# A change to a kernel

A Trainium2 kernel in Tile. Each change is traced through the code before it is run; then its result is given, and at the end why.

## The inputs

From the reference program:

~~~python
kernel_name = 'mk_seq_preln_d4_jaxref_r8_f404c4'
~~~

The reference program's inputs, by name, type and shape:

~~~text
L0_attn_x: float32 [8, 512, 128]
L0_attn_Wq: float32 [128, 128]
L0_attn_gq: float32 [128]
L0_attn_bq: float32 [128]
L0_attn_Wk: float32 [128, 128]
L0_attn_gk: float32 [128]
L0_attn_bk: float32 [128]
L0_attn_Wv: float32 [128, 128]
L0_attn_gv: float32 [128]
L0_attn_bv: float32 [128]
L0_attn_Wp: float32 [128, 128]
L0_attn_bp: float32 [128]
L0_ffn_Wm: float32 [128, 128]
L0_ffn_bm: float32 [128]
L0_ffn_expert_emb: float32 [16, 16]
L0_ffn_W1: float32 [16, 16, 64]
L0_ffn_b1: float32 [16, 64]
L0_ffn_W2: float32 [16, 64, 16]
L0_ffn_b2: float32 [16, 16]
L0_ffn_Wo: float32 [128, 128]
L0_ffn_bo: float32 [128]
L1_attn_w_qkv: float32 [384, 128]
L1_attn_w_out: float32 [128, 128]
L1_ffn_index_b: int32 [256]
L1_ffn_index_t: int32 [256]
L1_ffn_sw1: float32 [64, 128]
L1_ffn_sb1: float32 [64]
L1_ffn_sw2: float32 [64, 128]
L1_ffn_sb2: float32 [64]
L1_ffn_sw3: float32 [128, 64]
L1_ffn_sb3: float32 [128]
L1_ffn_s_ln_g: float32 [64]
L1_ffn_s_ln_b: float32 [64]
L1_ffn_sg_w: float32 [1, 128]
L1_ffn_sg_b: float32 [1]
L1_ffn_eg_w: float32 [8, 128]
L1_ffn_eg_b: float32 [8]
L1_ffn_exp_bias: float32 [8]
L1_ffn_ew1: float32 [8, 64, 128]
L1_ffn_eb1: float32 [8, 64]
L1_ffn_ew2: float32 [8, 64, 128]
L1_ffn_eb2: float32 [8, 64]
L1_ffn_ew3: float32 [8, 128, 64]
L1_ffn_eb3: float32 [8, 128]
L1_ffn_sel_ln_g: float32 [64]
L1_ffn_sel_ln_b: float32 [64]
L2_attn_q_w: float32 [16, 64, 128]
L2_attn_q_b: float32 [16, 1, 64]
L2_attn_k_w: float32 [16, 64, 128]
L2_attn_k_b: float32 [16, 1, 64]
L2_attn_v_w: float32 [16, 64, 128]
L2_attn_v_b: float32 [16, 1, 64]
L2_attn_l_w: float32 [128, 1024]
L2_attn_l_b: float32 [1, 128]
L2_ffn_expert_weights: float32 [1024, 2]
L2_ffn_expert_indices: int32 [1024, 2]
L2_ffn_w1_A: float32 [512, 128]
L2_ffn_w1_B: float32 [512, 512]
L2_ffn_w2_A: float32 [512, 512]
L2_ffn_w2_B: float32 [512, 128]
L3_attn_W1: float32 [128, 128]
L3_attn_W2: float32 [128, 128]
L3_attn_bias: float32 [128]
L3_attn_embeddings_table: float32 [21, 128]
L3_ffn_w_gate: float32 [352, 128]
L3_ffn_w_up: float32 [352, 128]
L3_ffn_w_down: float32 [128, 352]
~~~

## The kernel

This version passes the check below. Parts that the changes do not touch are left out, as marked.

~~~python
from contextlib import ExitStack, contextmanager
import numpy as np
import concourse.bacc as bacc
import concourse.bass as bass
import concourse.tile as tile
from concourse import mybir
from concourse.bass_utils import run_bass_kernel_spmd
F32 = mybir.dt.float32
I32 = mybir.dt.int32
U32 = mybir.dt.uint32
AF = mybir.ActivationFunctionType
ALU = mybir.AluOpType
AX = mybir.AxisListType
P = 128
D = 128
NB = 8
TB = 512
J = TB // P
NT = NB * J
EPS = 1e-5
def _constants():
    p = np.arange(P)
# ... lines 23 to 50 stand in the diff
        "wv": w["L0_attn_Wv"].T,
        "wp": w["L0_attn_Wp"].T,
        "gamma": np.stack([w["L0_attn_gq"], w["L0_attn_gk"], w["L0_attn_gv"]], 1),
        "beta": np.stack([w["L0_attn_bq"], w["L0_attn_bk"], w["L0_attn_bv"]], 1),
    }
    blobs["f0"] = {
        "wm": w["L0_ffn_Wm"],
        "bm": w["L0_ffn_bm"][:, None],
        "emb": np.tile(w["L0_ffn_expert_emb"], (8, 1)),
        "w1": np.tile(w["L0_ffn_W1"].transpose(1, 0, 2).reshape(16, 1024), (8, 1)),
        "b1": np.tile(w["L0_ffn_b1"].T, (2, 1)),
        "w2": np.tile(w["L0_ffn_W2"].transpose(1, 0, 2).reshape(64, 256), (2, 1)),
        "b2": np.tile(w["L0_ffn_b2"], (8, 1)),
        "wo": w["L0_ffn_Wo"],
    }
    pad = np.zeros((64, D), np.float32)
# ... lines 67 to 79 left out
    blobs["a2"] = {
        "q": w["L2_attn_q_w"].reshape(1024, D).T,
        "k": w["L2_attn_k_w"].reshape(1024, D).T,
        "v": w["L2_attn_v_w"].reshape(1024, D).T,
        "qb": w["L2_attn_q_b"].reshape(8, P).T,
        "kb": w["L2_attn_k_b"].reshape(8, P).T,
        "l": _rows(w["L2_attn_l_w"].T),
    }
    blobs["f2"] = {
        "w1a": w["L2_ffn_w1_A"].T,
# ... lines 90 to 102 stand in the diff
    }
    blobs["rows"] = {
        "sb12": np.concatenate([w["L1_ffn_sb1"], w["L1_ffn_sb2"]])[None, :],
        "gates": np.concatenate([w["L1_ffn_eg_b"], w["L1_ffn_sg_b"]])[None, :],
        "eb1": w["L1_ffn_eb1"].reshape(1, 512),
        "eb2": w["L1_ffn_eb2"].reshape(1, 512),
    }
    blobs["bc"] = {
# ... lines 111 to 122 left out
    for blob, parts in blobs.items():
        at, spans[blob] = 0, {}
# ... lines 125 to 129 left out
def body(ctx, tc, dram, spans, x_in, ib, it, ic, ei, out):
    nc = tc.nc
    const = ctx.enter_context(tc.tile_pool(name="const", bufs=1))
    resid = ctx.enter_context(tc.tile_pool(name="resid", bufs=1))
    stat = ctx.enter_context(tc.tile_pool(name="stat", bufs=3))
    norm = ctx.enter_context(tc.tile_pool(name="norm", bufs=2))
    banks = {}
    @contextmanager
    def psum(tags):
        with tc.tile_pool(name="psum", bufs=1, space=bass.MemoryType.PSUM) as pool:
            banks.update(pool=pool, tags=tags)
            yield
    def bank2():
        return banks["pool"].tile([P, 2, TB], F32, tag="two", name="ps2", bufs=banks["tags"]["two"])
    def bank3():
# ... lines 145 to 177 stand in the diff
    half = const.tile([P, 64], F32, tag="half", name="half")
    nc.vector.memset(half, -0.5)
    turn = [0]
    def evacuate(dst, src):
        turn[0] ^= 1
        if turn[0]:
            nc.scalar.copy(dst, src)
        else:
            nc.vector.tensor_copy(dst, src)
    def rstd_(t, var):
        nc.gpsimd.tensor_scalar(t, var, EPS, None, ALU.add)
        nc.gpsimd.tensor_tensor(t, t, half[:, : t.shape[-1]], ALU.pow)
    def normed(b, bias=None):
        s6 = stat.tile([P, J, 6], F32, tag="s6", name="s6")
        mv = stat.tile([P, J, 2], F32, tag="mv", name="mv")
        rs = stat.tile([P, J], F32, tag="rs", name="rs")
# ... lines 194 to 198 left out
        xn = norm.tile([P, J, D], F32, tag="xn", name="xn")
# ... lines 200 to 208 left out
    def ln_block(b, xt=None, bias=None):
        xn = normed(b, bias)
        ps = bank()
        for j in range(J):
            nc.tensor.transpose(ps[:, j * P : (j + 1) * P], xn[:, j, :], ident)
        if xt is None:
            xt = norm.tile([P, TB], F32, tag="xt", name="xt")
        evacuate(xt, ps)
        return xn, xt
    def mm(out_, lhs, rhs, start=True, stop=True):
        nc.tensor.matmul(out_, lhs, rhs, start=start, stop=stop)
    def by_token(terms, bias, width=D, tiles=J):
        ps = bank()
        pv = ps[:, : tiles * width].rearrange("p (j n) -> p j n", j=tiles)
        n = len(terms)
        for j in range(tiles):
            for i, (lhs, rhs) in enumerate(terms):
                last = bias is None and j == tiles - 1 and i == n - 1
                mm(pv[:, j, :], lhs(j), rhs, start=(j == 0 and i == 0), stop=last)
        if bias is not None:
            mm(pv, ones, bias.unsqueeze(1).to_broadcast([1, tiles, width]), start=False, stop=True)
        return pv
    def add_to_residual(b, pv):
        nc.vector.tensor_tensor(x[b], x[b], pv, ALU.add)
    def cols(t, j):
        return t[:, j * P : (j + 1) * P]
    def l0_attn():
        with tc.tile_pool(name="a0", bufs=2) as wp, tc.tile_pool(name="a0h", bufs=1) as hp:
# ... lines 237 to 249 left out
            sc = hp.tile([P, 3], F32, tag="sc", name="sc")
# ... lines 251 to 285 left out
    def l0_ffn():
        with ExitStack() as st:
            once = st.enter_context(tc.tile_pool(name="f0c", bufs=1))
            gp = tc.tile_pool(name="f0g", bufs=2)
            w1 = once.tile([P, 16, 2, 64], F32, tag="w1", name="w1")
            w2 = once.tile([P, 16, 2, 16], F32, tag="w2", name="w2")
# ... lines 292 to 316 left out
            acc = once.tile([P, NB, TB], F32, tag="acc", name="acc")
# ... lines 318 to 322 left out
            def route(b, wp):
# ... lines 324 to 359 left out
                two = bank2()
                for j in range(J):
                    nc.tensor.transpose(cols(two[:, 0, :], j), both_f[:, j, :], ident)
                g = wp.tile([P, TB], F32, tag="g", name="g")
                evacuate(g, two[:, 0, :])
                nc.sync.dma_start(gates[b], g)
                mm(two[:, 1, :], b2_f, g)
                evacuate(acc[:, b, :], two[:, 1, :])
            with psum({"two": 3, "one": 2}), gp as wp:
                for b in range(NB):
                    route(b, wp)
# ... lines 371 to 382 stand in the diff
                hm = wp.tile([P, 4, TB], F32, tag="hm", name="hm", bufs=3)
                p1, p3 = bank("first"), bank3()
                for i in (1, 2, 3, 0):
                    r = slice(32 * i, 32 * (i + 1))
                    mm(
                        p3[:, i - 1, :] if i else p1,
                        w1[r, e, :, :].rearrange("p a i -> p (a i)"),
                        h[r, b, :],
                    )
                bias = f0["b1"][:, e : e + 1]
# ... lines 393 to 395 left out
            def second_half(b, e, hm, gs):
                po = bank()
                for i in range(4):
                    mm(
                        po[32 * i : 32 * (i + 1), :],
                        w2[:, e, :, :].rearrange("p a o -> p (a o)"),
                        hm[:, i, :],
                    )
                pr = wp.tile([P, TB], F32, tag="pr", name="pr")
                nc.vector.tensor_tensor(pr, po, gs, ALU.mult)
                nc.gpsimd.tensor_tensor(acc[:, b, :], acc[:, b, :], pr, ALU.add)
            def finish(b):
                terms = [(lambda j: acc[:, b, j * P : (j + 1) * P], f0["wo"])]
                add_to_residual(b, by_token(terms, None))
            units = [(b, e) for b in range(NB) for e in range(16)]
# ... lines 411 to 419 stand in the diff
                    if n < len(units):
                        hms[n] = first_half(*units[n])
                    if n < 2:
# ... lines 423 to 431 stand in the diff
    def l1_attn():
        with tc.tile_pool(name="a1", bufs=2) as wp:
            def feature_map(dst, src, shape):
                ex = wp.tile(shape, F32, tag=f"ex{len(shape)}", name="ex")
                re = wp.tile(shape, F32, tag=f"re{len(shape)}", name="re")
                nc.scalar.activation(ex, src, AF.Exp)
                nc.scalar.activation(re, src, AF.Relu)
                nc.vector.scalar_tensor_tensor(dst, ex, 1.0, re, ALU.min, ALU.add)
            for b in range(NB):
                _, xt = ln_block(b)
# ... lines 442 to 474 left out
    def l1_ffn():
        with ExitStack() as st:
# ... lines 477 to 495 left out
            def gated(dst, xt, tiles):
                pv = by_token([(lambda j: cols(xt, j), l1["sw12"])], rows["sb12"], tiles=tiles)
                s = wp.tile([P, J, 64], F32, tag="silu", name="silu")
                nc.scalar.activation(s[:, :tiles, :], pv[:, :, :64], AF.Silu)
                nc.vector.tensor_tensor(dst, s[:, :tiles, :], pv[:, :, 64:], ALU.mult)
# ... lines 501 to 516 left out
            one = once.tile([P, 2, 8], F32, tag="one", name="one")
# ... lines 518 to 537 left out
                at = wp.tile([P, 8], U32, tag="at", name="at")
# ... lines 539 to 631 left out
            for b in range(NB):
# ... lines 633 to 643 left out
                pc = by_token([(lambda j, m=m: cols(put[:, m, :], j), val[:, m, :]) for m in range(2)], None)
                for j in range(J):
                    t = b * J + j
                    for src, by in ((pv, rest), (pc, inv)):
                        nc.vector.scalar_tensor_tensor(
                            x[b][:, j, :],
                            src[:, j, :],
                            by[:, t : t + 1],
                            x[b][:, j, :],
# ... lines 653 to 674 stand in the diff
                    pq, pk = bank(), bank()
                    mm(pq, cols(a2["q"], cc), xts[b])
                    mm(pk, cols(a2["k"], cc), xts[b])
                    q = wp.tile([P, TB], F32, tag="q", name="q", bufs=3)
                    k = wp.tile([P, TB], F32, tag="k", name="k", bufs=3)
                    nc.scalar.activation(q, pq, AF.Identity, bias=qb[:, cc : cc + 1], scale=0.125)
# ... lines 681 to 718 stand in the diff
            def context(n):
                ex, sm, vs = exs.pop(n)
                ps = bank("c")
                for kt in range(J):
                    for i in range(2):
# ... lines 724 to 730 stand in the diff
                ct = wp.tile([P, TB], F32, tag="ct", name="ct")
                nc.scalar.copy(ct, ps)
                return ct
            def output(n, ct):
                b, cc = divmod(n, 8)
                if cc == 0:
                    outs[b] = bank("o")
                for j in range(J):
                    mm(
                        cols(outs[b], j),
                        cols(ct, j),
                        cols(a2["l"], cc),
                        start=(cc == 0 and j == 0),
                        stop=(cc == 7 and j == J - 1),
# ... lines 745 to 967 stand in the diff
    arrays["x"] = np.ascontiguousarray(w["L0_attn_x"].reshape(NT * P, D))
    arrays["ib"] = np.ascontiguousarray(w["L1_ffn_index_b"].reshape(1, 256))
    arrays["it"] = np.ascontiguousarray(w["L1_ffn_index_t"].reshape(1, 256))
    by_row = np.stack([w["L1_ffn_index_b"], w["L1_ffn_index_t"]]).reshape(2, 2, P)
    arrays["ic"] = np.ascontiguousarray(by_row.transpose(2, 0, 1))
    arrays["ei"] = np.ascontiguousarray(
        w["L2_ffn_expert_indices"].reshape(8, P, 2).transpose(1, 0, 2)
    )
# ... lines 976 to 988 left out
~~~

## The check

Each version is built for the chip and then run in the instruction-level simulator with its race detector on. The run must end, and the outputs must be finite and agree with the reference within bounds. A version can fail by a data race, a semaphore race, a deadlock, NaN or inf, wrong values, a read of memory that it has not written, or a refusal by the build. The simulator fills memory that was never written with NaN and refuses most reads of bytes that still belong to an earlier tile. Tile gives a tile its slot at its first write; tiles of one tag take their slots in the order in which the code first writes them, while other ready work may be reordered; a deadlock over slots is found when the kernel is built.

## Change 1, to the kernel above

~~~diff
--- before.py
+++ after.py
@@ -23,28 +23,25 @@
     ident = np.eye(P)
     mask8 = p[:, None] // 8 == p[None, :] // 8
     mask16 = p[:, None] // 16 == p[None, :] // 16
-    expand = np.zeros((P, 4, P))
-    for e in range(8):
-        expand[e, e // 2, (e % 2) * 64 : (e % 2 + 1) * 64] = 1.0
     parts = {
         "ident": ident,
         "mask8": mask8,
         "mask16": mask16,
-        "eq16": p[:, None] % 16 == np.arange(16)[None, :],
         "half16": (p[:, None] // 16) % 2 == np.arange(2)[None, :],
         "half64": p[:, None] // 64 == np.arange(2)[None, :],
         "rank16": np.broadcast_to(16.0 - np.arange(16), (P, 16)),
         "iota512": np.broadcast_to(np.arange(512), (P, 512)),
         "iota8": np.broadcast_to(np.arange(8), (P, 8)),
         "token": np.arange(NT)[None, :] * P + p[:, None],
-        "expand": expand.reshape(P, 4 * P),
     }
     return {k: np.asarray(v, np.float32) for k, v in parts.items()}
 def _rows(a, chunk=P):
     k = a.shape[0] // chunk
     return a.reshape(k, chunk, a.shape[1]).transpose(1, 0, 2).reshape(chunk, k * a.shape[1])
 def _layout(w):
-    blobs = {"c": _constants()}
+    parts = _constants()
+    late = ("ident", "iota8")
+    blobs = {"c": {k: parts.pop(k) for k in late}, "ce": parts}
     blobs["a0"] = {
         "wq": w["L0_attn_Wq"].T,
         "wk": w["L0_attn_Wk"].T,
@@ -90,13 +87,15 @@
         "w1b": _rows(w["L2_ffn_w1_B"]),
         "w2a": _rows(w["L2_ffn_w2_A"].T),
         "w2b": _rows(w["L2_ffn_w2_B"]),
-        "ew": w["L2_ffn_expert_weights"].reshape(8, P, 2).transpose(1, 0, 2).reshape(P, 16),
     }
     pad3 = np.zeros((32, D), np.float32)
     blobs["l3"] = {
         "w1": w["L3_attn_W1"],
         "w2": w["L3_attn_W2"],
         "taps": w["L3_attn_embeddings_table"].T,
+    }
+    blobs["l3w"] = {
+        "ew": w["L2_ffn_expert_weights"].reshape(8, P, 2).transpose(1, 0, 2).reshape(P, 16),
         "gate": _rows(np.concatenate([w["L3_ffn_w_gate"], pad3], 0)),
         "up": _rows(np.concatenate([w["L3_ffn_w_up"], pad3], 0)),
         "down": w["L3_ffn_w_down"],
@@ -145,33 +144,37 @@
         return banks["pool"].tile([P, 3, TB], F32, tag="three", name="ps3", bufs=banks["tags"]["three"])
     def bank(tag="one"):
         return banks["pool"].tile([P, TB], F32, tag=tag, name="ps1", bufs=banks["tags"][tag])
-    def load(blob, engine):
+    early = ExitStack()
+    first = early.enter_context(tc.tile_pool(name="first", bufs=1))
+    def load(blob, engine, pool=const):
         rows, cols = dram[blob].shape
-        t = const.tile([rows, cols], F32, tag=f"blob_{blob}", name=f"blob_{blob}")
+        t = pool.tile([rows, cols], F32, tag=f"blob_{blob}", name=f"blob_{blob}")
         engine.dma_start(t, dram[blob])
         return {k: t[:, lo:hi] for k, (lo, hi) in spans[blob].items()}
     x = [resid.tile([P, J, D], F32, tag=f"x{b}", name=f"x{b}") for b in range(NB)]
     c = load("c", nc.scalar)
+    c.update(load("ce", nc.scalar, first))
     for b in range(NB):
         nc.sync.dma_start(x[b], x_in[b * TB : (b + 1) * TB, :].rearrange("(j p) d -> p j d", p=P))
-    a0 = load("a0", nc.scalar)
-    rows = load("rows", nc.scalar)
+    a0 = load("a0", nc.scalar, first)
+    rows = load("rows", nc.scalar, first)
     n_bc = dram["bc"].shape[1]
     bc_t = const.tile([P, n_bc], F32, tag="blob_bc", name="blob_bc")
     nc.sync.dma_start(bc_t, dram["bc"].partition_broadcast(P))
     bc = {k: bc_t[:, lo:hi] for k, (lo, hi) in spans["bc"].items()}
-    f0 = load("f0", nc.scalar)
-    l1 = load("l1", nc.sync)
-    idx_bc = const.tile([P, 2, 256], I32, tag="idx_bc", name="idx_bc")
-    idx_col = const.tile([P, 2, 2], I32, tag="idx_col", name="idx_col")
+    f0 = load("f0", nc.scalar, first)
+    l1 = load("l1", nc.sync, first)
+    idx_bc = first.tile([P, 2, 256], I32, tag="idx_bc", name="idx_bc")
+    idx_col = first.tile([P, 2, 2], I32, tag="idx_col", name="idx_col")
     for k, src in enumerate((ib, it)):
         nc.sync.dma_start(idx_bc[:, k, :], src.partition_broadcast(P))
     nc.sync.dma_start(idx_col, ic)
-    exp_i = const.tile([P, 8, 2], I32, tag="exp_i", name="exp_i")
+    exp_i = first.tile([P, 8, 2], I32, tag="exp_i", name="exp_i")
     nc.sync.dma_start(exp_i, ei)
+    l3 = load("l3", nc.sync)
+    l3w = load("l3w", nc.sync, first)
+    f2 = load("f2", nc.sync)
     a2 = load("a2", nc.sync)
-    f2 = load("f2", nc.sync)
-    l3 = load("l3", nc.sync)
     ident = c["ident"]
     ones = const.tile([1, P], F32, tag="ones", name="ones")
     nc.vector.memset(ones, 1.0)
@@ -371,12 +374,12 @@
             st.enter_context(psum({"three": 2, "first": 1, "one": 1}))
             wp = st.enter_context(tc.tile_pool(name="f0", bufs=2))
             def spread(b, k):
-                gs = wp.tile([P, 4, TB], F32, tag="gs", name="gs", bufs=4)
-                src = gates[b].rearrange("(h k e) t -> k h e t", h=8, k=4)[k]
+                gs = wp.tile([P, 2, TB], F32, tag="gs", name="gs", bufs=6)
+                src = gates[b].rearrange("(h k e) t -> k h e t", h=8, k=8)[k]
                 for hd in range(8):
                     nc.sync.dma_start(
                         gs[16 * hd : 16 * (hd + 1), :, :],
-                        src[hd].unsqueeze(0).to_broadcast([16, 4, TB]),
+                        src[hd].unsqueeze(0).to_broadcast([16, 2, TB]),
                     )
                 return gs
             def first_half(b, e):
@@ -411,9 +414,9 @@
             with tc.manual_schedule():
                 gs = {}
                 def fetch(n):
-                    if n < 4 * NB:
-                        gs[n] = spread(n // 4, n % 4)
-                for n in range(3):
+                    if n < 8 * NB:
+                        gs[n] = spread(n // 8, n % 8)
+                for n in range(5):
                     fetch(n)
                 hms = {}
                 for n in range(len(units) + 2):
@@ -423,9 +426,9 @@
                         continue
                     k = n - 2
                     b, e = units[k]
-                    if k % 4 == 0:
-                        fetch(k // 4 + 3)
-                    second_half(b, e, hms.pop(k), gs[k // 4][:, e % 4, :])
+                    if k % 2 == 0:
+                        fetch(k // 2 + 5)
+                    second_half(b, e, hms.pop(k), gs[k // 2][:, e % 2, :])
                     if e == 2 and b > 0:
                         finish(b - 1)
                 finish(NB - 1)
@@ -653,22 +656,145 @@
                             ALU.mult,
                             ALU.add,
                         )
-    def l2_attn():
-        with tc.tile_pool(name="a2", bufs=2) as wp:
+    I3 = 352
+    chunks = [(0, P), (1, P), (2, I3 - 2 * P)]
+    def fp4_scale(pool, src, blocks):
+        shape = [P, blocks, 16]
+        s3 = src.rearrange("p (n k) -> p n k", k=16)
+        sc = pool.tile([P, blocks], F32, tag=f"fsc{blocks}", name="fsc")
+        rc = pool.tile([P, blocks], F32, tag=f"frc{blocks}", name="frc")
+        a = pool.tile(shape, F32, tag=f"fa{blocks}", name="fa")
+        nc.vector.tensor_reduce(sc, s3, AX.X, ALU.max, apply_absolute_value=True)
+        nc.vector.tensor_scalar(sc, sc, 1.0 / 6.0, 1e-12, ALU.mult, ALU.max)
+        nc.vector.tensor_scalar(rc, sc, 1.0 + 2.0**-22, None, ALU.mult)
+        nc.vector.reciprocal(rc, rc)
+        nc.vector.tensor_tensor(a, s3, rc.unsqueeze(2).to_broadcast(shape), ALU.mult)
+        return sc, a
+    def fp4_round(pool, dst, sc, a, blocks):
+        shape = [P, blocks, 16]
+        m = pool.tile(shape, F32, tag=f"fm{blocks}", name="fm")
+        nc.vector.tensor_scalar(
+            m.bitcast(I32), a.bitcast(I32), 0x7F800000, None, ALU.bitwise_and
+        )
+        nc.vector.tensor_scalar(m, m, 1.0, 1.5 * 2.0**22, ALU.max, ALU.mult)
+        nc.vector.tensor_tensor(a, a, m, ALU.add)
+        nc.vector.tensor_tensor(a, a, m, ALU.subtract)
+        nc.gpsimd.tensor_tensor(
+            dst.rearrange("p (n k) -> p n k", k=16),
+            a,
+            sc.unsqueeze(2).to_broadcast(shape),
+            ALU.mult,
+        )
+    def late_weights():
+        wt = {}
+        with tc.tile_pool(name="lw", bufs=1) as wp:
+            for name in ("gate", "up"):
+                wq = wp.tile([P, 3 * D], F32, tag="wq", name="wq_" + name)
+                fp4_round(wp, wq, *fp4_scale(wp, l3w[name], 24), 24)
+                ps = bank()
+                for i, n in chunks:
+                    nc.tensor.transpose(ps[:, i * P : i * P + n], cols(wq, i)[:n], ident[:n, :n])
+                wt[name] = const.tile([P, I3], F32, tag="wt_" + name, name="wt_" + name)
+                evacuate(wt[name], ps[:, :I3])
+            wq = wp.tile([P, I3], F32, tag="wq", name="wq_down")
+            fp4_round(wp, wq, *fp4_scale(wp, l3w["down"], 22), 22)
+            ps = bank()
+            for i, n in chunks:
+                nc.tensor.transpose(ps[:n, i * P : (i + 1) * P], wq[:, i * P : i * P + n], ident)
+            wt["down"] = const.tile([P, 3, P], F32, tag="wd", name="wd")
+            evacuate(wt["down"][:, :2, :], ps[:, : 2 * P].rearrange("p (i n) -> p i n", i=2))
+            evacuate(wt["down"][:96, 2, :], ps[:96, 2 * P : 3 * P])
+            ef = wp.tile([P, 8, 2], F32, tag="ef", name="ef")
+            nc.vector.tensor_copy(ef, exp_i)
+            ew = l3w["ew"].rearrange("p (t k) -> p t k", t=8)
+            gk = wp.tile([P, 2, 8, 8], F32, tag="gk", name="gk")
+            for t in range(8):
+                for k in range(2):
+                    nc.vector.tensor_scalar(
+                        gk[:, k, t, :],
+                        c["iota8"],
+                        ef[:, t, k : k + 1],
+                        ew[:, t, k : k + 1],
+                        ALU.is_equal,
+                        ALU.mult,
+                    )
+            gate = wp.tile([P, 8, 8], F32, tag="gate", name="gate")
+            nc.vector.tensor_tensor(gate, gk[:, 0, :, :], gk[:, 1, :, :], ALU.add)
+            gates2 = tc.dram_tile([8, 2, TB], F32, name="gates2")
+            for b in range(2):
+                pg = bank()
+                for j in range(J):
+                    nc.tensor.transpose(pg[:8, j * P : (j + 1) * P], gate[:, b * J + j, :], ident)
+                gt = wp.tile([8, TB], F32, tag="gt", name="gt", bufs=2)
+                evacuate(gt, pg[:8, :])
+                nc.sync.dma_start(gates2[:, b, :], gt)
+        return wt, gates2
+    def late(wt, gates2):
+        with tc.tile_pool(name="a2", bufs=2) as wp, tc.tile_pool(name="l3", bufs=1) as lp:
+            N = NB * 8
             qb = wp.tile([P, 8], F32, tag="qb", name="qb", bufs=1)
-            nc.vector.tensor_scalar(qb, a2["qb"], 0.125, None, ALU.mult)
             xts, vs_, qks, exs, outs = {}, {}, {}, {}, {}
-            N = NB * 8
-            def norm_(b):
-                if b < NB:
-                    _, xts[b] = ln_block(b, bias="lb")
-                    vs_[b] = wp.tile([P, J, 1024], F32, tag="v", name="v")
-            def values(b, u):
-                if b < NB:
-                    j, s = u // 2, slice(u % 2 * TB, (u % 2 + 1) * TB)
+            steps = {}
+            def at(frame, hook, *fs):
+                steps.setdefault((frame, hook), []).extend(fs)
+            def hook(frame, kind):
+                for f in steps.pop((frame, kind), ()):
+                    f()
+            def norm_steps(b, dst, bias=None):
+                t = {}
+                def stats():
+                    s6 = stat.tile([P, J, 6], F32, tag="s6", name="s6")
+                    t["mv"] = mv = stat.tile([P, J, 2], F32, tag="mv", name="mv")
+                    t["rs"] = rs = stat.tile([P, J], F32, tag="rs", name="rs")
+                    for j in range(J):
+                        nc.vector.bn_stats(s6[:, j, :], x[b][:, j, :])
+                    for j in range(J):
+                        nc.vector.bn_aggr(mv[:, j, :], s6[:, j, :])
+                    rstd_(rs, mv[:, :, 1])
+                def scale():
+                    mv, rs = t["mv"], t["rs"]
+                    nb = stat.tile([P, J], F32, tag="nb", name="nb")
+                    t["xn"] = xn = norm.tile([P, J, D], F32, tag="xn", name="xn")
+                    nc.vector.scalar_tensor_tensor(nb, mv[:, :, 0], -1.0, rs, ALU.mult, ALU.mult)
+                    for j in range(J):
+                        nc.scalar.activation(
+                            xn[:, j, :],
+                            x[b][:, j, :],
+                            AF.Identity,
+                            bias=nb[:, j : j + 1],
+                            scale=rs[:, j : j + 1],
+                        )
+                    if bias is not None:
+                        nc.gpsimd.tensor_tensor(
+                            x[b], x[b], bc[bias].unsqueeze(1).to_broadcast([P, J, D]), ALU.add
+                        )
+                def turn_():
                     ps = bank()
-                    mm(ps, cols(xts[b], j), a2["v"][:, s])
-                    nc.vector.tensor_tensor(vs_[b][:, j, s], ps, bc["vb"][:, s], ALU.add)
+                    for j in range(J):
+                        nc.tensor.transpose(cols(ps, j), t["xn"][:, j, :], ident)
+                    nc.scalar.copy(dst(), ps)
+                return stats, scale, turn_, t
+            def new_xt(b):
+                def make():
+                    xts[b] = wp.tile([P, TB], F32, tag="xt", name="xt")
+                    return xts[b]
+                return make
+            def values(n):
+                if n < N:
+                    b, cc = divmod(n, 8)
+                    ps = bank()
+                    pv = ps.rearrange("p (j n) -> p j n", j=J)
+                    for j in range(J):
+                        mm(
+                            pv[:, j, :],
+                            cols(xts[b], j),
+                            cols(a2["v"], cc),
+                            start=(j == 0),
+                            stop=(j == J - 1),
+                        )
+                    vs_[n] = v = wp.tile([P, J, P], F32, tag="v", name="v")
+                    bias = cols(bc["vb"], cc).unsqueeze(1).to_broadcast([P, J, P])
+                    nc.vector.tensor_tensor(v, pv, bias, ALU.add)
             def queries(n):
                 if n < N:
                     b, cc = divmod(n, 8)
@@ -681,38 +807,36 @@
                     nc.vector.tensor_scalar(k, pk, a2["kb"][:, cc : cc + 1], None, ALU.add)
                     qks[n] = q, k
             def scores(n, half):
-                b, cc = divmod(n, 8)
                 q, k = qks[n]
                 if half == 0:
-                    ex = wp.tile([P, 2, J, TB], F32, tag="ex", name="ex")
+                    ex = {}
                     sm = wp.tile([P, J, 2], F32, tag="sm", name="sm")
                     vs = wp.tile([P, J, 2, 64], F32, tag="vs", name="vs")
                     exs[n] = ex, sm, vs
                 ex, sm, vs = exs[n]
-                tiles = slice(2 * half, 2 * half + 2)
                 for kt in (2 * half, 2 * half + 1):
                     ps = bank2()
                     for i in range(2):
                         r = slice(64 * i, 64 * (i + 1))
                         mm(ps[:, i, :], k[r, kt * P : (kt + 1) * P], q[r, :])
+                    ex[kt] = wp.tile([P, 2, TB], F32, tag="ex", name="ex", bufs=7)
                     nm = wp.tile([P, 2], F32, tag="nm", name="nm", bufs=4)
                     nc.vector.tensor_reduce(nm, ps, AX.X, ALU.max, negate=True)
                     for i in range(2):
                         nc.scalar.activation(
-                            ex[:, i, kt, :],
+                            ex[kt][:, i, :],
                             ps[:, i, :],
                             AF.Exp,
                             bias=nm[:, i : i + 1],
                             accum_out=sm[:, kt, i : i + 1],
                         )
             def weigh(n, half):
-                b, cc = divmod(n, 8)
                 ex, sm, vs = exs[n]
                 tiles = slice(2 * half, 2 * half + 2)
                 nc.vector.reciprocal(sm[:, tiles, :], sm[:, tiles, :])
                 nc.gpsimd.tensor_tensor(
                     vs[:, tiles, :, :],
-                    vs_[b][:, tiles, cc * P : (cc + 1) * P].rearrange("p j (i n) -> p j i n", i=2),
+                    vs_[n][:, tiles, :].rearrange("p j (i n) -> p j i n", i=2),
                     sm[:, tiles, :].unsqueeze(3).to_broadcast([P, 2, 2, 64]),
                     ALU.mult,
                 )
@@ -724,7 +848,7 @@
                         mm(
                             ps[64 * i : 64 * (i + 1), :],
                             vs[:, kt, i, :],
-                            ex[:, i, kt, :],
+                            ex[kt][:, i, :],
                             start=(kt == 0),
                             stop=(kt == J - 1),
                         )
@@ -745,223 +869,269 @@
                     )
                 if cc == 7:
                     add_to_residual(b, outs[b].rearrange("p (j d) -> p j d", j=J))
-            with tc.manual_schedule():
-                norm_(0)
-                queries(0)
-                queries(1)
-                for u in range(8):
-                    values(0, u)
-                norm_(1)
-                for n in range(N + 1):
-                    b, cc = divmod(n, 8)
-                    if n < N:
-                        scores(n, 0)
-                    ct = context(n - 1) if n > 0 else None
-                    if n < N:
-                        weigh(n, 0)
-                        scores(n, 1)
-                    queries(n + 2)
-                    if n > 0:
-                        output(n - 1, ct)
-                    if n < N:
-                        values(b + 1, cc)
-                        weigh(n, 1)
-                    if cc == 7:
-                        norm_(b + 2)
-    def l2_ffn():
-        with ExitStack() as st:
-            once = st.enter_context(tc.tile_pool(name="f2c", bufs=1))
-            wp = st.enter_context(tc.tile_pool(name="f2", bufs=2))
-            ef = once.tile([P, 8, 2], F32, tag="ef", name="ef")
-            nc.vector.tensor_copy(ef, exp_i)
-            ew = f2["ew"].rearrange("p (t k) -> p t k", t=8)
-            gk = once.tile([P, 2, 8, 8], F32, tag="gk", name="gk")
-            for t in range(8):
-                for k in range(2):
-                    nc.vector.tensor_scalar(
-                        gk[:, k, t, :],
-                        c["iota8"],
-                        ef[:, t, k : k + 1],
-                        ew[:, t, k : k + 1],
-                        ALU.is_equal,
-                        ALU.mult,
-                    )
-            gate = once.tile([P, 8, 8], F32, tag="gate", name="gate")
-            nc.vector.tensor_tensor(gate, gk[:, 0, :, :], gk[:, 1, :, :], ALU.add)
             w1b = f2["w1b"].rearrange("p (c f) -> p c f", c=4)
             w2a = f2["w2a"].rearrange("p (f e) -> p f e", f=4)
-            for b in range(2):
-                pg = bank()
-                for j in range(J):
-                    nc.tensor.transpose(pg[:8, j * P : (j + 1) * P], gate[:, b * J + j, :], ident)
-                gt = wp.tile([8, TB], F32, tag="gt", name="gt")
-                evacuate(gt, pg[:8, :])
-                _, xt = ln_block(b)
-                cg = wp.tile([P, 4, TB], F32, tag="cg", name="cg")
-                for cc in range(4):
+            ges = {}
+            def fetch(b):
+                ges[b] = lp.tile([P, 4, TB], F32, tag="ge", name="ge")
+                for i in range(2):
+                    nc.sync.dma_start(
+                        ges[b][64 * i : 64 * (i + 1), :, :],
+                        gates2.rearrange("(c i) b t -> i b c t", i=2)[i, b]
+                        .unsqueeze(0)
+                        .to_broadcast([64, 4, TB]),
+                    )
+            def experts(b, xt):
+                cg = lp.tile([P, 4, TB], F32, tag="cg", name="cg")
+                hms, pcs = {}, {}
+                def low(cc):
                     pa = bank()
                     mm(pa, cols(f2["w1a"], cc), xt)
-                    a = wp.tile([P, TB], F32, tag="a", name="a")
-                    evacuate(a, pa)
-                    hm = wp.tile([P, 4, 2, TB], F32, tag="hm", name="hm")
-                    for f in range(4):
+                    a = lp.tile([P, TB], F32, tag="lowa", name="lowa", bufs=2)
+                    nc.vector.tensor_copy(a, pa)
+                    return a
+                def up(cc, a, fs):
+                    for f in fs:
+                        hms[cc, f] = wp.tile([P, 2, TB], F32, tag="ex", name="hm", bufs=7)
                         p1 = bank2()
                         for i in range(2):
                             r = slice(64 * i, 64 * (i + 1))
                             mm(p1[:, i, :], w1b[r, cc, f * P : (f + 1) * P], a[r, :])
-                        nc.scalar.activation(hm[:, f, :, :], p1, AF.Gelu)
-                    pc = bank()
-                    for f in range(4):
+                        nc.scalar.activation(hms[cc, f], p1, AF.Gelu)
+                def down(cc, fs):
+                    if fs[0] == 0:
+                        pcs[cc] = bank("c")
+                    for f in fs:
                         for i in range(2):
                             e = 2 * cc + i
                             mm(
-                                pc[64 * i : 64 * (i + 1), :],
+                                pcs[cc][64 * i : 64 * (i + 1), :],
                                 w2a[:, f, e * 64 : (e + 1) * 64],
-                                hm[:, f, i, :],
+                                hms[cc, f][:, i, :],
                                 start=(f == 0),
                                 stop=(f == 3),
                             )
-                    pe = bank()
-                    mm(pe, cols(c["expand"], cc)[:8], gt)
-                    ge = wp.tile([P, TB], F32, tag="ge", name="ge")
-                    evacuate(ge, pe)
-                    nc.vector.tensor_tensor(cg[:, cc, :], pc, ge, ALU.mult)
-                terms = [(lambda j, i=i: cols(cg[:, i, :], j), cols(f2["w2b"], i)) for i in range(4)]
-                add_to_residual(b, by_token(terms, None))
-    def l3_attn():
-        with tc.tile_pool(name="a3", bufs=2) as wp:
-            pad = 20
-            for b in range(NB):
-                xp = wp.tile([P, pad + TB], F32, tag="xp", name="xp")
-                nc.gpsimd.memset(xp[:, :pad], 0.0)
-                ln_block(b, xp[:, pad:], "b3")
-                acc = wp.tile([P, TB], F32, tag="acc", name="acc")
-                nc.vector.tensor_scalar(
-                    acc, xp[:, pad - 1 : pad - 1 + TB], l3["taps"][:, 1:2], None, ALU.mult
-                )
-                for i in range(2, pad + 1):
-                    nc.vector.scalar_tensor_tensor(
-                        acc,
-                        xp[:, pad - i : pad - i + TB],
-                        l3["taps"][:, i : i + 1],
-                        acc,
-                        ALU.mult,
-                        ALU.add,
-                    )
-                terms = [
-                    (lambda j, xp=xp: xp[:, pad + j * P : pad + (j + 1) * P], l3["w1"]),
-                    (lambda j, acc=acc: cols(acc, j), l3["w2"]),
-                ]
-                add_to_residual(b, by_token(terms, None))
-    def fp4(pool, dst, src, blocks):
-        shape = [P, blocks, 16]
-        s3 = src.rearrange("p (n k) -> p n k", k=16)
-        magic = 1.5 * 2.0**22
-        def whole(tag):
-            return pool.tile(shape, F32, tag=f"{tag}{blocks}", name=tag)
-        sc = pool.tile([P, blocks], F32, tag=f"fsc{blocks}", name="fsc")
-        rc = pool.tile([P, blocks], F32, tag=f"frc{blocks}", name="frc")
-        a, m = whole("fa"), whole("fm")
-        nc.vector.tensor_reduce(sc, s3, AX.X, ALU.max, apply_absolute_value=True)
-        nc.vector.tensor_scalar(sc, sc, 1.0 / 6.0, 1e-12, ALU.mult, ALU.max)
-        nc.vector.tensor_scalar(rc, sc, 1.0 + 2.0**-22, None, ALU.mult)
-        nc.vector.reciprocal(rc, rc)
-        nc.vector.tensor_tensor(a, s3, rc.unsqueeze(2).to_broadcast(shape), ALU.mult)
-        nc.vector.tensor_scalar(
-            m.bitcast(I32), a.bitcast(I32), 0x7F800000, None, ALU.bitwise_and
-        )
-        nc.vector.tensor_scalar(m, m, 1.0, magic, ALU.max, ALU.mult)
-        nc.vector.tensor_tensor(a, a, m, ALU.add)
-        nc.vector.tensor_tensor(a, a, m, ALU.subtract)
-        nc.gpsimd.tensor_tensor(
-            dst.rearrange("p (n k) -> p n k", k=16),
-            a,
-            sc.unsqueeze(2).to_broadcast(shape),
-            ALU.mult,
-        )
-    def l3_ffn():
-        with ExitStack() as st:
-            once = st.enter_context(tc.tile_pool(name="f3c", bufs=1))
-            wp = st.enter_context(tc.tile_pool(name="f3", bufs=1))
-            w3 = st.enter_context(tc.tile_pool(name="f3b", bufs=2))
-            I = 352
-            chunks = [(0, P), (1, P), (2, I - 2 * P)]
-            wt = {}
-            for name in ("gate", "up"):
-                wq = once.tile([P, 3 * D], F32, tag="wq_" + name, name="wq_" + name)
-                fp4(wp, wq, l3[name], 24)
-                ps = bank()
-                for i, n in chunks:
-                    nc.tensor.transpose(ps[:, i * P : i * P + n], cols(wq, i)[:n], ident[:n, :n])
-                wt[name] = once.tile([P, I], F32, tag="wt_" + name, name="wt_" + name)
-                evacuate(wt[name], ps[:, :I])
-            wq = once.tile([P, I], F32, tag="wq_down", name="wq_down")
-            fp4(wp, wq, l3["down"], 22)
-            ps = bank()
-            for i, n in chunks:
-                nc.tensor.transpose(ps[:n, i * P : (i + 1) * P], wq[:, i * P : i * P + n], ident)
-            wd = once.tile([P, 3, P], F32, tag="wd", name="wd")
-            evacuate(wd[:, :2, :], ps[:, : 2 * P].rearrange("p (i n) -> p i n", i=2))
-            evacuate(wd[:96, 2, :], ps[:96, 2 * P : 3 * P])
-            for b in range(NB):
-                xn = normed(b)
-                xq = w3.tile([P, TB], F32, tag="xq", name="xq")
-                fp4(w3, xq, xn.rearrange("p j d -> p (j d)"), 32)
+                    if fs[-1] == 3:
+                        nc.vector.tensor_tensor(cg[:, cc, :], pcs[cc], ges[b][:, cc, :], ALU.mult)
+                a = low(0)
+                for cc in range(5):
+                    nxt = low(cc + 1) if cc < 3 else None
+                    for fs in ((0, 1), (2, 3)):
+                        if cc < 4:
+                            up(cc, a, fs)
+                        if cc > 0:
+                            down(cc - 1, fs)
+                    a = nxt
                 ps = bank()
                 for j in range(J):
-                    nc.tensor.transpose(cols(ps, j), cols(xq, j), ident)
-                xt = norm.tile([P, TB], F32, tag="xt", name="xt")
-                evacuate(xt, ps)
-                h = w3.tile([P, J, I], F32, tag="h", name="h")
-                for j in range(J):
-                    pg = bank2()
-                    mm(pg[:, 0, :I], cols(xt, j), wt["gate"])
-                    mm(pg[:, 1, :I], cols(xt, j), wt["up"])
-                    s = w3.tile([P, I], F32, tag="s", name="s")
-                    nc.scalar.activation(s, pg[:, 0, :I], AF.Silu)
-                    nc.vector.tensor_tensor(h[:, j, :], s, pg[:, 1, :I], ALU.mult)
-                hq = w3.tile([P, J, I], F32, tag="hq", name="hq")
-                for i in range(0, J, 2):
-                    fp4(
-                        w3,
-                        hq[:, i : i + 2, :].rearrange("p j i -> p (j i)"),
-                        h[:, i : i + 2, :].rearrange("p j i -> p (j i)"),
-                        44,
+                    for i in range(4):
+                        mm(
+                            cols(ps, j),
+                            cols(cg[:, i, :], j),
+                            cols(f2["w2b"], i),
+                            start=(j == 0 and i == 0),
+                            stop=(j == J - 1 and i == 3),
+                        )
+                add_to_residual(b, ps.rearrange("p (j d) -> p j d", j=J))
+                if b == 0:
+                    fetch(1)
+            pad = 20
+            def layer3(b, f0_):
+                t = {}
+                def new_xp():
+                    t["xp"] = xp = lp.tile([P, pad + TB], F32, tag="xp", name="xp", bufs=2)
+                    nc.gpsimd.memset(xp[:, :pad], 0.0)
+                    return xp[:, pad:]
+                def tap(i):
+                    return t["xp"][:, pad - i : pad - i + TB], l3["taps"][:, i : i + 1]
+                def conv_v(*taps):
+                    for i in taps:
+                        src, w = tap(i)
+                        if i == 1:
+                            t["acc"] = lp.tile([P, TB], F32, tag="acc", name="acc", bufs=2)
+                            nc.vector.tensor_scalar(t["acc"], src, w, None, ALU.mult)
+                        else:
+                            nc.vector.scalar_tensor_tensor(
+                                t["acc"], src, w, t["acc"], ALU.mult, ALU.add
+                            )
+                def conv_s(*taps):
+                    for i in taps:
+                        src, w = tap(i)
+                        new = "acs" not in t
+                        tag = "acs" if new else "prod"
+                        p = lp.tile([P, TB], F32, tag=tag, name=tag, bufs=2 if new else 3)
+                        nc.scalar.activation(p, src, AF.Copy, scale=w)
+                        if new:
+                            t["acs"] = p
+                        else:
+                            nc.gpsimd.tensor_tensor(t["acs"], t["acs"], p, ALU.add)
+                def join():
+                    nc.vector.tensor_tensor(t["acc"], t["acc"], t["acs"], ALU.add)
+                def conv_out():
+                    ps = bank()
+                    for j in range(J):
+                        for i, (lhs, w) in enumerate(
+                            ((t["xp"][:, pad:], l3["w1"]), (t["acc"], l3["w2"]))
+                        ):
+                            mm(
+                                cols(ps, j),
+                                cols(lhs, j),
+                                w,
+                                start=(j == 0 and i == 0),
+                                stop=(j == J - 1 and i == 1),
+                            )
+                    add_to_residual(b, ps.rearrange("p (j d) -> p j d", j=J))
+                def quant_x1():
+                    src = t2["xn"].rearrange("p j d -> p (j d)")
+                    t["fx"] = fp4_scale(lp, src, 32)
+                def quant_x2():
+                    t["xq"] = t["fx"][1].rearrange("p n k -> p (n k)")
+                    fp4_round(lp, t["xq"], *t["fx"], 32)
+                def turn_x():
+                    ps = bank()
+                    for j in range(J):
+                        nc.tensor.transpose(cols(ps, j), cols(t["xq"], j), ident)
+                    t["xt"] = lp.tile([P, TB], F32, tag="xt3", name="xt3", bufs=2)
+                    nc.scalar.copy(t["xt"], ps)
+                def gated(j):
+                    if j == 0:
+                        t["h"] = lp.tile([P, J, I3], F32, tag="h", name="h")
+                    pg, pu = bank(), bank()
+                    mm(pg[:, :I3], cols(t["xt"], j), wt["gate"])
+                    mm(pu[:, :I3], cols(t["xt"], j), wt["up"])
+                    s = lp.tile([P, I3], F32, tag="s", name="s", bufs=2)
+                    nc.scalar.activation(s, pg[:, :I3], AF.Tanh, scale=0.5)
+                    nc.vector.scalar_tensor_tensor(s, s, 1.0, pg[:, :I3], ALU.add, ALU.mult)
+                    nc.vector.scalar_tensor_tensor(
+                        t["h"][:, j, :], s, 0.5, pu[:, :I3], ALU.mult, ALU.mult
                     )
-                po = bank()
-                ht = w3.tile([P, J, 3, P], F32, tag="ht", name="ht")
-                for j in range(J):
-                    pt = bank()
-                    for i, n in chunks:
-                        nc.tensor.transpose(
-                            pt[:n, i * P : (i + 1) * P], hq[:, j, i * P : i * P + n], ident
+                def part(name, i):
+                    return t[name][:, 2 * i : 2 * i + 2, :].rearrange("p j i -> p (j i)")
+                def quant_h1(i):
+                    t["fh", i] = fp4_scale(lp, part("h", i), 44)
+                def quant_h2(i):
+                    fp4_round(lp, part("h", i), *t["fh", i], 44)
+                def turn_h(i):
+                    if i == 0:
+                        t["ht"] = lp.tile([P, J, 3, P], F32, tag="ht", name="ht")
+                    for j in (2 * i, 2 * i + 1):
+                        pt = bank()
+                        for k, n in chunks:
+                            nc.tensor.transpose(
+                                pt[:n, k * P : (k + 1) * P], t["h"][:, j, k * P : k * P + n], ident
+                            )
+                        nc.scalar.copy(
+                            t["ht"][:, j, :2, :], pt[:, : 2 * P].rearrange("p (i n) -> p i n", i=2)
                         )
-                    evacuate(ht[:, j, :2, :], pt[:, : 2 * P].rearrange("p (i n) -> p i n", i=2))
-                    evacuate(ht[:96, j, 2, :], pt[:96, 2 * P : 3 * P])
-                for j in range(J):
-                    for i, n in chunks:
-                        mm(
-                            cols(po, j),
-                            ht[:n, j, i, :],
-                            wd[:n, i, :],
-                            start=(j == 0 and i == 0),
-                            stop=(j == J - 1 and i == 2),
-                        )
-                add_to_residual(b, po.rearrange("p (j d) -> p j d", j=J))
+                        nc.scalar.copy(t["ht"][:96, j, 2, :], pt[:96, 2 * P : 3 * P])
+                def down():
+                    po = bank()
+                    for j in range(J):
+                        for k, n in chunks:
+                            mm(
+                                cols(po, j),
+                                t["ht"][:n, j, k, :],
+                                wt["down"][:n, k, :],
+                                start=(j == 0 and k == 0),
+                                stop=(j == J - 1 and k == 2),
+                            )
+                    add_to_residual(b, po.rearrange("p (j d) -> p j d", j=J))
+                    nc.sync.dma_start(
+                        out[b * TB : (b + 1) * TB, :].rearrange("(j p) d -> p j d", p=P), x[b]
+                    )
+                stats, scale, turn_, _ = norm_steps(b, new_xp, "b3")
+                stats2, scale2, _, t2 = norm_steps(b, None)
+                plan = [
+                    (0, "E", stats),
+                    (1, "Y", scale),
+                    (1, "E", turn_),
+                    (2, "Y", lambda: (conv_s(11, 12, 13), conv_v(1, 2, 3))),
+                    (2, "E", lambda: (conv_s(14, 15), conv_v(4, 5, 6))),
+                    (3, "Y", lambda: (conv_s(16, 17, 18), conv_v(7, 8))),
+                    (3, "E", lambda: (conv_s(19, 20), conv_v(9, 10))),
+                    (4, "Y", join),
+                    (4, "E", conv_out),
+                    (5, "Y", stats2),
+                    (5, "E", scale2),
+                    (6, "Y", quant_x1),
+                    (7, "Y", quant_x2),
+                    (7, "E", turn_x),
+                    (8, "Y", lambda: gated(0)),
+                    (9, "Y", lambda: gated(1)),
+                    (10, "Y", lambda: gated(2)),
+                    (11, "Y", lambda: gated(3)),
+                    (11, "E", lambda: quant_h1(0)),
+                    (12, "E", lambda: quant_h2(0)),
+                    (13, "E", lambda: quant_h1(1)),
+                    (14, "Y", lambda: turn_h(0)),
+                    (14, "E", lambda: quant_h2(1)),
+                    (15, "Y", lambda: turn_h(1)),
+                    (15, "E", down),
+                ]
+                for frame, kind, f in plan:
+                    at(f0_ + frame, kind, f)
+            for b in range(2, NB):
+                stats, scale, turn_, _ = norm_steps(b, new_xt(b), "lb")
+                at(8 * b - 13, "E", stats)
+                at(8 * b - 12, "Y", scale)
+                at(8 * b - 10, "E", turn_)
+            start = [8 * b + (10 if b < 2 else 8) for b in range(NB)]
+            experts_after = {}
+            for b in range(2):
+                made = {}
+                def make(made=made):
+                    made["xt"] = lp.tile([P, TB], F32, tag="xt3", name="xt3", bufs=2)
+                    return made["xt"]
+                stats, scale, turn_, _ = norm_steps(b, make)
+                at(8 * b + 8, "E", stats)
+                at(8 * b + 9, "Y", scale)
+                at(8 * b + 9, "E", turn_)
+                experts_after[8 * b + 9] = (b, made)
+            for b in range(NB):
+                layer3(b, start[b])
+            with tc.manual_schedule():
+                nc.vector.tensor_scalar(qb, a2["qb"], 0.125, None, ALU.mult)
+                fetch(0)
+                for f in norm_steps(0, new_xt(0), "lb")[:3]:
+                    f()
+                queries(0)
+                queries(1)
+                values(0)
+                for f in norm_steps(1, new_xt(1), "lb")[:3]:
+                    f()
+                for n in range(start[-1] + 16):
+                    b, cc = divmod(n, 8)
+                    if n < N:
+                        scores(n, 0)
+                    if 0 < n <= N and n - 1 in exs:
+                        ct = context(n - 1)
+                    if n < N:
+                        weigh(n, 0)
+                    hook(n, "Y")
+                    if n < N:
+                        scores(n, 1)
+                    queries(n + 2)
+                    if 0 < n <= N:
+                        output(n - 1, ct)
+                    values(n + 1)
+                    if n < N:
+                        weigh(n, 1)
+                    hook(n, "E")
+                    if n in experts_after:
+                        ct = context(n)
+                        eb, made = experts_after[n]
+                        experts(eb, made["xt"])
+            assert not steps, steps
     with psum({"two": 2, "one": 4}):
         l0_attn()
+        late_args = late_weights()
     l0_ffn()
     with psum({"two": 2, "one": 4}):
         for step in (l1_attn, l1_ffn):
             step()
+    early.close()
     with psum({"two": 2, "c": 1, "o": 1, "one": 2}):
-        l2_attn()
-    with psum({"two": 2, "one": 4}):
-        for step in (l2_ffn, l3_attn, l3_ffn):
-            step()
-    for b in range(NB):
-        engine = nc.sync if b % 2 else nc.scalar
-        engine.dma_start(out[b * TB : (b + 1) * TB, :].rearrange("(j p) d -> p j d", p=P), x[b])
+        late(*late_args)
 def build(inputs):
     w = {k: np.asarray(v) for k, v in inputs.items()}
     arrays, spans = _joined(_layout(w))
~~~

### Trace

1. The hunks in order.
   - Constants: `eq16` and `expand` go. Blob `c` keeps `ident` and `iota8`; the rest becomes `ce`.
   - Blobs: `ew`, `gate`, `up` and `down` move to `l3w`.
   - Loads: a pool `first` holds `ce`, `a0`, `rows`, `f0`, `l1`, `l3w`, the index tiles and `exp_i`. The other blobs stay in `const`.
   - `l0_ffn`: `gs` goes from 4 slots of [P,4,TB] to 6 of [P,2,TB].
   - `late_weights`: the fp4 weights, and expert gates through DRAM `gates2`.
   - `late`: L2 attention, L2 experts and layer 3 under one `tc.manual_schedule()`, with hooks "Y" and "E" per frame. Among its tags are `xt`, `v`, `ex` (7), `xn`, `xt3`, `ge`, `cg`, `xp`, `acc`, `acs`, `prod`, `h`, `ht`, `s` and the fp4 tags. Its PSUM is two 2, c 1, o 1, one 2.
   - Driver: `early.close()` before `late`, with the output DMAs moved into `down`.

2. Pool `first`. Does `late` read anything from it? `late` uses `ident` (blob `c`), `a2`, `f2`, `l3`, `bc`, `half` and `wt`, all in `const`. `l3w`, `exp_i` and `c["iota8"]` are read in `late_weights`, before the close. `first` was opened after `norm`, and every later pool has closed by then, so nesting holds. Whether an omitted line reads `eq16` or `expand` cannot be seen.

3. `gs`. Rows of a gate tile are (h, k, e) with k=8 and e=2, so 8·8·2=128. Unit k reads `gs[k // 2][:, e % 2, :]`; k=0 gives expert 0 and k=15 gives part 7, index 1. Five are prefetched, and k=0 fetches the sixth. At k=2, fetch(6) takes the slot of gs[0], last read at k=1. Closed; the bytes fall from 4·8 KiB to 6·4 KiB.

4. `gates2` is [8,2,TB]. The view `(c i) b t -> i b c t` at [i, b] is [4,512], broadcast to 64 partitions; expert 2c+i lands on partitions 64i onward, matching `pcs`. `fetch(1)` follows the last `ge` reader in `experts(0)`. Closed.

5. PSUM in `late`: 2·2+1+1+2=8 banks. `gated` holds `pg, pu`, two of "one", and both are read before the next `bank()`. `queries` does likewise. `pcs[cc]` takes "c" after the previous product has read it, and `context(n)` copies "c" out before `experts`. "o" lives from cc=0 to the add at cc=7. Closed.

6. `ex`, 7 slots. Frame n: `scores(n, 0)` brings the live count to 4+2=6, `context(n-1)` frees 4, and `scores(n, 1)` gives 4. At frame 9 `context(9)` empties the tag. The experts then hold at most 4+2=6 `hm` tiles. At frame 10, `n - 1 in exs` is false and `ct` is kept for `output(9, ct)`. Closed.

7. `xt`, 2 slots. xt(b) is made at frame 8b-10, hook E. xt(b-2) is last read by `values(8b-9)`, called in frame 8b-10 before that hook. For b=2: frame 6, `values(7)`, then the hook. Closed. `v`: v(n+1) replaces v(n-1), last read in `weigh(n-1, 1)`. `q` and `k` with 3 slots hold n, n+1 and n+2, and `queries(n+2)` comes after `scores(n, 1)`.

8. `xn`, 2 slots. For b=3 the lb norm holds one from 12Y to 14E. Layer 0 (start 10) holds one at 11Y to 11E and one from 15E to 16Y. For b=5 the lb norm holds 28Y to 30E while layer 2 (start 24) holds 29E to 30Y. At most two are live.

9. Residual order. `output(8b+7)` runs in frame 8b+8 before hook E, where `stats` reads x[b] for b≥2. For b=7 that is frame 64, within `n <= N`. For b<2 the experts end frame 8b+9, and layer 3 starts at 8b+10. Closed.

10. Operands and arithmetic. `scalar_tensor_tensor(s, s, 1.0, pg...)` has one PSUM input. s=(tanh(x/2)+1)·x, then ·0.5·up, is SiLU times up. Taps 1..10 go through `conv_v` and 11..20 through `conv_s`, then are joined: every tap once. `conv_s` uses a [P,1] scale on ScalarE and SBUF adds on GpSimd. The GpSimd ops added by fp4 and the convolution touch no PSUM.

11. `xt3`, 2 slots, at frame 17E: the expert b=1 tile is made first (its step was added first), then layer 0's in `turn_x` (10+7). Two are live. The former ends with frame 17, the latter at 21Y. Layer 1 makes one at 25E. Closed.

12. Single-buffer tags of `lp`, whose pool is `bufs=1`. `start = [8 * b + (10 if b < 2 else 8) ...]` gives 10, 18, 24, 32, and so on, so layers 1 and 2 are only 6 frames apart. `h` is made by `gated(0)` at start+8 Y and last read by `turn_h(1)` at start+15 Y.
   - Layer 0: 18Y to 25Y; layer 1 makes its own at 26Y. Clear.
   - Layer 1: 26Y to 33Y.
   - Layer 2: makes its own at 24+8=32Y, one frame before layer 1's last reader.
   - Layers 2 and 3: 32Y to 39Y, then 40Y. Clear.
   Is there a second slot for `h`? The line is `t["h"] = lp.tile([P, J, I3], F32, tag="h", name="h")` with no `bufs`, and the pool is `tc.tile_pool(name="l3", bufs=1)`. There is one slot.

13. The order around frame 32. Hook Y was filled layer by layer, so it runs layer 1's `turn_h(0)` (18+14), then layer 2's `gated(0)`. The latter's second `scalar_tensor_tensor` on VectorE is the first write of the new `h`. It needs the slot of layer 1's `h`.
   That tile is still used by `quant_h2(1)` at 32E: VectorE rounding, then a GpSimd write into `part("h", 1)`. It is also used by `turn_h(1)` at 33Y, where TensorE transposes j=2 and 3. Both come later in the code, and the rounding comes later on VectorE's own queue.
   VectorE would wait for a release that depends on instructions queued behind that wait. The Trainium skill's PSUM page says VectorE queues are strict FIFO, so nothing passes the waiting write.

14. Could the scheduler move layer 1's readers ahead? The block is written under `tc.manual_schedule()`, and its frame plan relies on the written order, so the new `h` is requested with its predecessor live. The cycle is then fixed, and slot deadlocks are found while building. Other close pairs: `ht` of layer 1 spans 32Y to 33E and layer 2's begins at 38Y. `fa44` of layer 1 ends at 32E and layer 2's begins at 35E. `xp` of layer 1 ends at 22E and layer 2's begins at 25E. Only `h` overlaps.

15. Space. In `late`, `const` is roughly 50 KiB, `resid` 16, `norm` 8, `wp` about 56 and `lp` about 66. That is near 196 KiB, below the 208 KiB usable, though the `bc` blob is partly unseen. In `l0_ffn`, the smaller `gs` outweighs the added `wt` tiles. No refusal for space is shown.

16. Weighing. The data flow, PSUM banks and other tags hold. The one fault found is the single `h` slot, wanted at frame 32Y by layer 2 while layer 1 reads its tile until 33Y. It follows from the start list on every run of the manual order. The forecast is a slot deadlock reported at build.

Verdict before the run: it deadlocks (chance of passing: 6 in 100).

### Result

The version deadlocked.

~~~text
DeadlockException: Deadlock detected!
Tile h_9210 (needed by I-9218, InstTensorScalarPtr from kernel.py::1005) is waiting for a slot of tag 'h' (without tag= or offset=, a tile's tag is its name) of pool 'l3' (bufs=1); all of that tag's slots are held by h_8614.
Tile ps1_9236 (needed by I-9238, InstMatmult from kernel.py::222) is waiting for a slot of tag 'one' of pool 'psum' (bufs=2); all of that tag's slots are held by ps1_9212, ps1_9235.
If the tiles on a line above must be live at the same time, raise bufs= for their tag or give some of them another tag.
  line 1156, in kernel: nc, arrays = build(inputs)
  line 1152, in build: with tile.TileContext(nc) as tc, ExitStack() as ctx:
~~~

## Trying a fix

Steps 12 and 13 found this: h_9210 is layer 2's tile at frame 32, h_8614 layer 1's, and I-9218 the first write. The "one" line follows, since ps1_9212 is read by that stalled write. Starting every layer eight frames apart restores one live h without extra bytes.

~~~diff
--- before.py
+++ after.py
@@ -1076,5 +1076,5 @@
                 at(8 * b - 12, "Y", scale)
                 at(8 * b - 10, "E", turn_)
-            start = [8 * b + (10 if b < 2 else 8) for b in range(NB)]
+            start = [8 * b + 10 for b in range(NB)]
             experts_after = {}
             for b in range(2):
~~~

Each h now lives from start+8 to start+15, and the next begins at start+16. The lb norm holds xn in frames 4 to 6 modulo 8, the layers in frame 3 and from 7 to 0, so two slots suffice. The last layer runs from frame 66 to 81, which the loop covers. SBUF use stays the same. What remains is a fault behind the deadlock, in unseen space totals or a race. Chance of passing: 77 in 100.

The patched version passed the check.

The run confirms that starts eight frames apart remove the slot deadlock, though the patched version was not run on a chip. The patch cures the fault. It gives up the earlier start of layers 2 to 7: each begins two frames later, and the loop ends at frame 81 instead of 79. `bufs=2` on `h` would be another place, at 5.5 KiB per partition; no run tested it.

## Why change 1 failed

A tag has at most as many live tiles as slots, and a new tile's first write waits for the last use of the tile it replaces; under a manual order that last use must not be, or depend on, an instruction queued behind that write on its engine. The slot rule comes from the message and the check's notes, and the frames from the code. That a manual order keeps the written order is inferred, and the deadlock and the passing patch agree with it. Before the change, `h` came from pool `f3b` with `bufs=2`, in a plain loop over the blocks with no staggered layers.

On a chip. The build stops while the instructions are being ordered, so no program exists and nothing reaches a chip.

The trace in hindsight. The forecast was right. Step 12 decided it by computing the frames of the one `h` slot, and step 13 by naming the waiting write and the readers queued behind it. Step 14 took the written order under `tc.manual_schedule()` as fixed, partly an assumption about the builder; the deadlock bears it out. Its claim "Only `h` overlaps" agrees with the message, whose second line follows from the blocked reader. Steps 2 and 15 rested partly on left-out lines: unseen readers of `eq16` and `expand`, and the unseen part of `bc`. The patched version keeps those parts and passes, which settles both doubts for the check.

To carry over. For a hand-staggered plan under `tc.manual_schedule()`, compute the first write and last use of each tag's tiles over all stages that can overlap, including the order of steps inside a shared frame, and compare the number live at once with the tag's slots. Where the distances between starts differ, the closest starts are the first to examine.
